# A change to a kernel

A Trainium2 kernel in Tile for eight cores. Each change is traced through the code before it is run; then its result is given, and at the end why.

## The inputs

The reference program's inputs, by name, type and shape, before any split over the cores:

~~~text
x: bfloat16 [16, 192, 64, 64]
L0_conv_ln1_w: bfloat16 [192]
L0_conv_ln1_b: bfloat16 [192]
L0_conv_in_proj_w: bfloat16 [384, 192]
L0_conv_in_proj_b: bfloat16 [384]
L0_conv_dw_k: bfloat16 [192, 1, 3, 3]
L0_conv_le_k: bfloat16 [192, 1, 3, 3]
L0_conv_decay_logits: bfloat16 [4, 192]
L0_conv_mix_logits: bfloat16 [4, 192]
L0_conv_input_scale: bfloat16 [4, 192]
L0_conv_bn_w: bfloat16 [192]
L0_conv_bn_b: bfloat16 [192]
L0_conv_out_proj_w: bfloat16 [192, 192]
L0_conv_out_proj_b: bfloat16 [192]
L0_conv_ln2_w: bfloat16 [192]
L0_conv_ln2_b: bfloat16 [192]
L0_conv_fc1_w: bfloat16 [768, 192]
L0_conv_fc1_b: bfloat16 [768]
L0_conv_fc2_w: bfloat16 [192, 768]
L0_conv_fc2_b: bfloat16 [192]
L1_conv_w1: bfloat16 [48, 192]
L1_conv_gamma: bfloat16 [48]
L1_conv_beta: bfloat16 [48]
L1_conv_running_mean: bfloat16 [48]
L1_conv_running_var: bfloat16 [48]
L1_conv_w2: bfloat16 [1728, 48]
L1_conv_b2: bfloat16 [1728]
L1_conv_bias: bfloat16 [192]
~~~

## The kernel

This version passes the check below. Parts that the changes do not touch are left out, as marked.

~~~python
import numpy as np
import concourse.bass as bass
from concourse import mybir
from concourse.libnrt import PhysicalAddress, get_fabric, logical_to_physical_core_id
BF = mybir.dt.bfloat16
F32 = mybir.dt.float32
AF = mybir.ActivationFunctionType
O = mybir.AluOpType
AX = mybir.AxisListType
C, C2, HID, NPIX = 192, 384, 768, 4096
PRE = "L0_conv_"
def input_shard_spec():
    return {}
def view(ap, off, dims):
    return bass.AP(tensor=ap.tensor, offset=ap.offset + off, ap=[list(ap.ap[0])] + [list(d) for d in dims])
def dram(t, off, dims):
    return bass.AP(tensor=t.tensor if hasattr(t, "tensor") else t, offset=off, ap=[list(d) for d in dims])
def const_table():
    t = np.zeros((128, 176), np.float32)
    t[:, 0:128] = np.eye(128)
    t[:64, 128] = 1
    t[64:, 129] = 1
# ... lines 23 to 36 left out
PERIOD_A1 = """
    ip0:0 sm:3 xna:1 ip1:0 r:3 GT0:0 xnb:1 Pt0:0 bc:2 GT1:0 sb:5 Pt1:0 ip2:0 bs:2 sa:5 ip3:0 GT2:0 st:4
    Pt2:0 Pt3:0 GT3:0
"""
# ... lines 41 to 43 left out
PERIOD = """
    fa0:0 GA1:1 opA0:1 G0:0 fb0:0 x1A0:1 opA1:1 G1:0 X2A1:-1 oC0:-1 x1A1:1 t1:-2 oC1:-1 X2A0:-1 sA0:1
    opC:1 sA1:1 X2C:-1 fa1:0 t2:-2 pl:-1 hb:-1 x1C:1 sC:1 up:-1 tr0:2 G2:0 us:-1 c2:-2 bu:-1 fb1:0
    fc2A0:0 halo:-1 G3:0 stats:1 fc2A1:0 GA0:2 sm:1 fa2:0 c1:-2 rr:1 fc2A2:0 G4:0 fb2:0 gc:-1 gate:-1
    bcA0:1 G5:0 bcC:1 nA0:1 fc2A3:0 nC:1 taps:-1 fc2A4:0 wA:-1 bcA1:1 t0:-1 fc2A5:0 nA1:1 tr1:2 c0:-1
"""
TAPS = ((0, 0), (0, 1), (0, 2), (1, 0))
def mask_of(a, b):
    return get_fabric().get_dma_mask(a.rid, int(a.se_id), b.rid, int(b.se_id))
def kernel(tc, ins, outs):
    nc = tc.nc
    V, S, T, G, SY = nc.vector, nc.scalar, nc.tensor, nc.gpsimd, nc.sync
    out = outs[0][:, :, :, :].rearrange("b c h w -> b c (h w)")
    x = ins["x"][:, :, :, :].rearrange("b c h w -> b c (h w)")
    P = lambda n: ins[PRE + n]
    Q = lambda n: ins["L1_conv_" + n]
    def mm(o, l, r, start=True, stop=True):
        T.matmul(o, l, r, start=start, stop=stop, skip_group_check=True)
    pid = nc.partition_id()
    table = nc.inline_tensor(const_table())
    pools = {}
    def openp(name, kind="sb", **kw):
        c = (tc.sbuf_pool if kind == "sb" else tc.psum_pool)(name=name, bufs=1, reuse_waits="tile", **kw)
        p = c.__enter__()
        pools[name] = c
        return p
    def closep(name):
        pools.pop(name).__exit__(None, None, None)
    def tl(pool, shape, dt, name, bufs=1):
        return pool.tile(shape, dt, name=name, tag=name, bufs=bufs)
    cst = openp("cst")
    pA = openp("pA", side="right")
    cf = tl(cst, [128, 176], F32, "cf")
    G.dma_start(cf[:], table[:])
    cb = tl(cst, [128, 176], BF, "cb")
    V.tensor_copy(cb[:], cf[:])
    ident, identf = cb[:, 0:128], cf[:, 0:128]
    ones_b = cb[:, 168:169]
    Pt = tl(pA, [128, 96, 2, 66], BF, "Pt")
    GT = tl(pA, [128, 8, 3, 32, 2, 8], BF, "GT")
    S1 = [tl(pA, [128, 32 * 198], BF, f"S1_{i}") for i in range(2)]
    S2a = [tl(pA, [128, 2, 16 * 132], BF, f"S2a_{i}") for i in range(2)]
    S2d = [tl(pA, [128, 2, 16 * 128], BF, f"S2d_{i}") for i in range(2)]
    SVs = {}
    G.memset(Pt[:, :, :, 0:1], 0.0)
    G.memset(Pt[:, :, :, 65:66], 0.0)
    D1 = nc.dram_tensor("D1", [64 + C * 198 + 64], BF, kind="Internal")
    D2a = nc.dram_tensor("D2a", [64 + C * 132 + 64], BF, kind="Internal")
    D2d = nc.dram_tensor("D2d", [C * 128 + 64], BF, kind="Internal")
    DV = nc.dram_tensor("DV", [96 * 512], BF, kind="Internal")
    WTA = tl(cst, [128, 2, 2, 96], BF, "WTA")
    WTB = tl(cst, [128, 2, 2, 96], BF, "WTB")
    G.memset(WTB[64:128], 0.0)
    pf = tl(cst, [96, 2, 14], F32, "pf")
    wk = openp("wk", side="right")
    wloads = []
    def ldw(**kw):
        wloads.append(lambda: SY.dma_start(**kw))
    wo_raw = tl(wk, [96, 2, C], BF, "wo_raw")
    ldw(out=wo_raw[:], in_=P("out_proj_w")[:, :].rearrange("(b p) c -> p b c", p=96))
    f2raw = tl(wk, [96, 2, HID], BF, "f2raw")
    ldw(out=f2raw[:], in_=P("fc2_w")[:, :].rearrange("(b p) c -> p b c", p=96))
    f1raw = tl(wk, [128, 6, C], BF, "f1raw")
    ldw(out=f1raw[:], in_=P("fc1_w")[:, :].rearrange("(b p) c -> p b c", p=128))
    lw = tl(wk, [128, C], BF, "lw")
    lb = tl(wk, [128, C], BF, "lb")
    ldw(out=lw[:], in_=dram(P("ln2_w")[:], 0, [[0, 128], [1, C]]))
    ldw(out=lb[:], in_=dram(P("ln2_b")[:], 0, [[0, 128], [1, C]]))
    bi = tl(wk, [6, 128], BF, "bi")
    ldw(out=bi[:], in_=P("fc1_b")[:].rearrange("(b p) -> b p", p=128))
    w1r = tl(wk, [48, 256], BF, "w1r")
    ldw(out=w1r[:, 0:C], in_=Q("w1")[:, :])
    rows = tl(wk, [7, C], BF, "rows")
    for k, v in enumerate((P("out_proj_b"), P("fc2_b"), Q("bias"))):
        ldw(out=rows[k:k + 1], in_=v[:].unsqueeze(0))
    lrow = tl(wk, [4, 48], BF, "lrow")
    for k, n in enumerate(("gamma", "beta", "running_mean", "running_var")):
        ldw(out=lrow[k:k + 1], in_=Q(n)[:].unsqueeze(0))
    w2v = Q("w2")[:, :].rearrange("(c k) r -> c k r", k=9)
    b2v = Q("b2")[:].rearrange("(c k) -> c k", k=9)
    w2r = tl(wk, [128, 2, 4, 48], BF, "w2r")
    b2r = tl(wk, [128, 2, 4], BF, "b2r")
    ldw(out=w2r[:, 0], in_=w2v[0:128, 0:4])
    ldw(out=b2r[:, 0], in_=b2v[0:128, 0:4])
    for i in range(2):
        ldw(out=w2r[64 * i:64 * i + 64, 1], in_=w2v[128:192, 0:4])
        ldw(out=b2r[64 * i:64 * i + 64, 1], in_=b2v[128:192, 0:4])
    xs = openp("xs")
    psA = openp("psA", "ps")
    chunks = [(i, cidx) for i in range(2) for cidx in range(4)]
    xbuf = {}
    def load_x(n):
        i, cidx = chunks[n]
        xa = tl(xs, [128, 1024], BF, "xa", 7)
        xb = tl(xs, [128, 1024], BF, "xb", 7)
        sl = slice(cidx * 1024, cidx * 1024 + 1024)
        SY.dma_start(out=xa[:], in_=x[bass.ds(pid * 2 + i, 1), 0:128, sl].rearrange("o c t -> (o c) t"))
        SY.dma_start(out=xb[:], in_=x[bass.ds(pid * 2 + i, 1), 128:192, sl].to_broadcast([2, 64, 1024]))
        xbuf[n] = (xa, xb)
    load_x(0)
# ... lines 144 to 148 left out
    SY.dma_start(out=prm[8:12], in_=P("input_scale")[:, :])
    SY.dma_start(out=prm[12:13], in_=P("bn_w")[:].unsqueeze(0))
    SY.dma_start(out=prm[13:14], in_=P("bn_b")[:].unsqueeze(0))
    kt = tl(xs, [96, 2, 2, 9], BF, "kt")
    SY.dma_start(out=kt[:, 0], in_=P("dw_k")[:, :, :, :].rearrange("(h j) o a b -> j h (o a b)", j=96))
# ... lines 154 to 156 left out
    for k, n in enumerate(("ln1_w", "ln1_b")):
        S.dma_start(out=ln[:, 0, k:k + 1], in_=P(n)[0:128].unsqueeze(1))
        S.dma_start(out=ln[0:64, 1, k:k + 1], in_=P(n)[128:192].unsqueeze(1))
    brow = tl(xs, [65, C2], BF, "brow")
    S.dma_start(out=brow[64:65], in_=P("in_proj_b")[:].unsqueeze(0))
    for n in range(2, 7):
        load_x(n)
    for f in wloads:
        f()
    def inproj_weights():
# ... lines 167 to 169 left out
        jw = tl(xs, [128, 2], BF, "jw")
        V.tensor_scalar(jw[:, 0:1], lnf[:, 0:1], -1.0 / C, None, O.mult)
        V.tensor_scalar(jw[0:64, 1:2], lnf[0:64, 1:2], -1.0 / C, None, O.mult)
        dA = tl(xs, [128, 128], BF, "dA")
        dB = tl(xs, [64, 64], BF, "dB")
        V.tensor_scalar(dA[:], ident, lnf[:, 0:1], None, O.mult)
        V.tensor_scalar(dB[:], ident[0:64, 0:64], lnf[0:64, 1:2], None, O.mult)
        ra = tl(xs, [128, C2], BF, "ra")
        rb = tl(xs, [64, C2], BF, "rb")
        pa_ = tl(psA, [128, 2, 1024], BF, "bc")
        for b in range(3):
            T.transpose(pa_[:, 0, b * 128:b * 128 + 128], wraw[:, b, 0:128], ident)
        for b in range(3):
            T.transpose(pa_[0:64, 1, b * 128:b * 128 + 128], wraw[:, b, 128:192], ident)
        S.activation(ra[:], pa_[:, 0, 0:C2], AF.Copy, bias=0.0, scale=1.0)
        S.activation(rb[:], pa_[0:64, 1, 0:C2], AF.Copy, bias=0.0, scale=1.0)
        wst.update(dA=dA, dB=dB, jw=jw, ra=ra, rb=rb)
    wst = {}
    def WT_fold():
        dA, dB, jw, ra, rb = (wst[k] for k in ("dA", "dB", "jw", "ra", "rb"))
        po = tl(psA, [128, 4, 256], F32, "ip", 2)
        po = po[:].rearrange("p a b -> p (a b)")
        oA, oB = po[:, 0:C2], po[:, 512:512 + C2]
# ... lines 193 to 201 left out
    def WT_evac():
        oA, oB = wst["oA"], wst["oB"]
        V.tensor_copy(WTA[:], oA.rearrange("p (t h j) -> p h t j", t=2, h=2))
        S.activation(WTB[0:64], oB[0:64].rearrange("p (t h j) -> p h t j", t=2, h=2), AF.Copy, bias=0.0, scale=1.0)
        V.tensor_tensor(WTB[64:65], oB[64:65].rearrange("p (t h j) -> p h t j", t=2, h=2),
                        brow[64:65].rearrange("p (t h j) -> p h t j", t=2, h=2), O.add)
# ... lines 208 to 223 left out
        sm = tl(xs, [96, 2], F32, "sm")
# ... lines 225 to 227 left out
    def decay_tables():
        th, ti, ex, sm = (dk[k] for k in ("th", "ti", "ex", "sm"))
# ... lines 230 to 237 left out
        HV = xs.tile([96, 2, 2, 128], F32, name="HV", tag="HV", bufs=1)
# ... lines 239 to 254 left out
        HB = tl(xs, [96, 2, 128], BF, "HB")
        V.tensor_copy(HB[:], HV[:, 0])
        HW = tl(xs, [96, 128, 2, 2], BF, "HW")
# ... lines 258 to 281 left out
    def load_S1(q):
        k = q % 2
        SY.dma_start(out=S1[k][:], in_=dram(D1[:], 64 + 1 + 32 * q * 198, [[96 * 198, 2], [-1, 64], [1, 32 * 198]]))
    def load_S2(q):
        k = q % 2
        for h in range(2):
            c0 = 96 * h + 32 * q
            SY.dma_start(out=S2a[k][:, h], in_=dram(D2a[:], 64 + 1 + c0 * 132, [[16 * 132, 2], [-1, 64], [1, 16 * 132]]))
            SY.dma_start(out=S2d[k][:, h], in_=dram(D2d[:], 63 + c0 * 128, [[16 * 128, 2], [-1, 64], [1, 16 * 128]]))
    def load_SV(g):
        SVs[g] = tl(pA, [128, 8, 256], BF, "SV", 4)
        SY.dma_start(out=SVs[g][:], in_=dram(DV[:], g * 8 * 512, [[2, 128], [512, 8], [1, 256]]))
# ... lines 294 to 297 left out
    def small_var(st, n, eps, pool):
        t1 = tl(pool, [128, n], F32, "lt1", 2)
        V.tensor_scalar(t1[:], st[:, 0], 1.0 / C, None, O.mult)
        V.tensor_tensor(t1[:], t1[:], t1[:], O.mult)
        V.scalar_tensor_tensor(t1[:], st[:, 1], 1.0 / C, t1[:], O.mult, O.subtract)
        V.tensor_scalar(t1[:], t1[:], 0.0, eps, O.max, O.add)
        return t1
    def small_pow(t1, n, out_bf):
        G.tensor_tensor(out_bf, t1, cf[:, 169:170].to_broadcast([128, n]), O.pow)
    def small_r(st, n, eps, out_bf, pool):
        small_pow(small_var(st, n, eps, pool)[:], n, out_bf)
    def chunk(n):
        ops, t = {}, {}
        i, cidx = chunks[n]
        def op(f):
            ops[f.__name__] = f
            return f
        @op
        def sa():
            t["sa"] = tl(xs, [128, 1024], BF, "sa", 3)
            xa = xbuf[n][0]
            V.tensor_tensor(t["sa"][:], xa[:], xa[:], O.mult)
        @op
        def sb():
            xb = xbuf[n][1]
            V.tensor_tensor(xb[64:128], xb[64:128], xb[64:128], O.mult)
        @op
        def st():
            xa, xb = xbuf[n]
            p = t["st"] = tl(psA, [128, 2, 8], F32, "st")
            first = True
            for k, a in enumerate((xa, t["sa"])):
                for blk in range(8):
                    mm(p[:, k, blk:blk + 1], a[:, blk * 128:blk * 128 + 128], ones_b, start=first)
                    first = False
            for blk in range(8):
                mm(p[:, :, blk], xb[:, blk * 128:blk * 128 + 128], cb[:, 166:168], start=False)
        @op
        def sm():
            t["var"] = small_var(t["st"], 8, 1e-6, xs)
        @op
        def r():
            t["r"] = tl(xs, [128, 8], BF, "r", 3)
            small_pow(t["var"][:], 8, t["r"][:])
        @op
        def bc():
            p = t["bc"] = tl(psA, [128, 1024], F32, "bc")
            for blk in range(8):
                mm(p[:, blk * 128:blk * 128 + 128], t["r"][:, blk:blk + 1].to_broadcast([128, 128]), ident)
        @op
        def bs():
            t["bs"] = tl(xs, [128, 1024], BF, "bs", 2)
            S.activation(t["bs"][:], t["bc"][:], AF.Copy, bias=0.0, scale=1.0)
        @op
        def xna():
            t["xna"] = tl(xs, [128, 1024], BF, "xna", 2)
            V.tensor_tensor(t["xna"][:], xbuf[n][0][:], t["bs"][:], O.mult)
        @op
        def xnb_():
            V.tensor_tensor(xnb[n % 2][0:64, :], xbuf[n][1][0:64, :], t["bs"][0:64, :], O.mult)
        ops["xnb"] = xnb_
        def block(b4):
            h0 = cidx * 16 + b4 * 4
            def ip():
                p = t[f"ip{b4}"] = tl(psA, [128, 4, 256], F32, "ip", 2)
                for rr in range(4):
                    tk = slice((b4 * 4 + rr) * 64, (b4 * 4 + rr) * 64 + 64)
                    for h in range(2):
                        mm(p[64 * h:64 * h + 64, rr, 0:192], t["xna"][:, tk], WTA[:, h].rearrange("p t j -> p (t j)"), start=True, stop=False)
                    for h in range(2):
                        mm(p[64 * h:64 * h + 64, rr, 0:192], xnb[n % 2][:, tk], WTB[:, h].rearrange("p t j -> p (t j)"), start=False)
            def gt():
                S.activation(GT[:, h0 // 8, :, :, i, h0 % 8:h0 % 8 + 4].rearrange("p q j r -> p (q j) r"),
                             t[f"ip{b4}"][:, :, 96:192].rearrange("p r j -> p j r"), AF.Sigmoid, bias=0.0, scale=1.0)
            def pt():
                S.activation(Pt[:, :, i, 1 + h0:5 + h0], t[f"ip{b4}"][:, :, 0:96].rearrange("p r j -> p j r"), AF.Copy, bias=0.0, scale=1.0)
            ops[f"ip{b4}"], ops[f"GT{b4}"], ops[f"Pt{b4}"] = ip, gt, pt
        for b4 in range(4):
            block(b4)
        return ops
    WO = tl(cst, [96, 2, C], BF, "WO")
    F1A = tl(cst, [128, 768], BF, "F1A")
    F1C = tl(cst, [128, 768], BF, "F1C")
    F2 = tl(cst, [128, 6, C], BF, "F2")
    f1b = tl(cst, [128, 6], F32, "f1b")
    W1 = tl(cst, [128, 2, 48], F32, "W1")
    B2f = tl(cst, [128, 2, 4], F32, "B2f")
    vec = tl(cst, [128, 2, 3], F32, "vec")
    W2 = tl(cst, [48, 2, 4, 128], BF, "W2")
    lf = tl(cst, [48, 4], F32, "lf")
    wf = tl(xs, [128, 6, 256], BF, "wf")
    fs = tl(xs, [128, 6], F32, "fs")
    ft = xs.tile([128, 3, C], F32, name="ft", tag="HV", bufs=1)
    def fold_bias(k):
        sl = slice(3 * k, 3 * k + 3)
        V.tensor_tensor(ft[:], f1raw[:, sl], lb[:].unsqueeze(1).to_broadcast([128, 3, C]), O.mult)
        V.tensor_reduce(f1b[:, sl], ft[:], AX.X, O.add)
    def fold_w(k):
        sl = slice(3 * k, 3 * k + 3)
        V.tensor_tensor(ft[:], f1raw[:, sl], lw[:].unsqueeze(1).to_broadcast([128, 3, C]), O.mult)
        V.tensor_reduce(fs[:, sl], ft[:], AX.X, O.add)
        V.tensor_scalar(fs[:, sl], fs[:, sl], 1.0 / C, None, O.mult)
        V.tensor_tensor(wf[:, sl, 0:C], ft[:], fs[:, sl].unsqueeze(2).to_broadcast([128, 3, C]), O.subtract)
        G.tensor_copy(wf[:, sl, 192:256], wf[:, sl, 128:192])
    def w_f1(dst, o):
        t_ = tl(psA, [128, 768], BF, "wpA")
        for b in range(6):
            T.transpose(t_[:, 128 * b:128 * b + 128], wf[:, b, o:o + 128], ident)
        S.activation(dst[:], t_[:], AF.Copy, bias=0.0, scale=1.0)
    def w_f2(m3):
        t_ = tl(psA, [128, 3, C], BF, "wpA")
        for m in range(3):
            for b in range(2):
                o = (m3 * 3 + m) * 128
                T.transpose(t_[:, m, 96 * b:96 * b + 96], f2raw[:, b, o:o + 128], ident[0:96, 0:96])
        S.activation(F2[:, 3 * m3:3 * m3 + 3], t_[:], AF.Copy, bias=0.0, scale=1.0)
    def w_misc():
        t_ = tl(psA, [96, 2, C], BF, "wpA")
        for h in range(2):
            for b in range(2):
                T.transpose(t_[:, h, 96 * b:96 * b + 96], wo_raw[:, b, 96 * h:96 * h + 96], ident[0:96, 0:96])
        S.activation(WO[:], t_[:], AF.Copy, bias=0.0, scale=1.0)
    def w_small():
        G.tensor_copy(w1r[:, 192:256], w1r[:, 128:192])
        t_ = tl(psA, [128, 256], BF, "wpA")
        for h in range(2):
            T.transpose(t_[:, 48 * h:48 * h + 48], w1r[:, 128 * h:128 * h + 128], ident[0:48, 0:48])
        T.transpose(t_[:, 96:102], bi[:], ident[0:6, 0:6])
        T.transpose(t_[:, 112:115], rows[0:3, 0:128], ident[0:3, 0:3])
        for i in range(2):
            T.transpose(t_[64 * i:64 * i + 64, 120:123], rows[0:3, 128:192], ident[0:3, 0:3])
        T.transpose(t_[0:48, 128:132], lrow[:], ident[0:4, 0:4])
        V.tensor_copy(W1[:], t_[:, 0:96].rearrange("p (a b) -> p a b", a=2))
        V.tensor_tensor(f1b[:], f1b[:], t_[:, 96:102], O.add)
        V.tensor_copy(vec[:], t_[:, 112:128].rearrange("p (a b) -> p a b", a=2)[:, :, 0:3])
        V.tensor_copy(lf[:], t_[0:48, 128:132])
        V.tensor_copy(B2f[:], b2r[:])
        V.tensor_scalar(lf[:, 3:4], lf[:, 3:4], 1e-5, None, O.add)
        G.tensor_tensor(lf[:, 3:4], lf[:, 3:4], cf[0:48, 169:170], O.pow)
        V.tensor_tensor(lf[:, 0:1], lf[:, 0:1], lf[:, 3:4], O.mult)
        V.tensor_tensor(lf[:, 2:3], lf[:, 2:3], lf[:, 0:1], O.mult)
        V.tensor_tensor(lf[:, 1:2], lf[:, 1:2], lf[:, 2:3], O.subtract)
        V.tensor_scalar(lf[:, 0:1], lf[:, 0:1], 1.0 / NPIX, None, O.mult)
    def w_w2():
        for h in range(2):
            t_ = tl(psA, [48, 4, 128], BF, "wpA")
            for k in range(4):
                T.transpose(t_[:, k], w2r[:, h, k], ident)
            V.tensor_copy(W2[:, h], t_[:])
    wpieces = [lambda: fold_bias(0), lambda: fold_bias(1), lambda: fold_w(0), lambda: fold_w(1),
               lambda: w_f1(F1A, 0), lambda: w_f1(F1C, 128), lambda: w_f2(0), lambda: w_f2(1), w_misc, w_small, w_w2]
    order = tc.manual_schedule(engines={mybir.EngineType.PE, mybir.EngineType.Activation, mybir.EngineType.DVE})
    order.__enter__()
    cks = [chunk(n) for n in range(8)]
    def run(*names):
        for w in names:
            k, n = w.split(":")
            cks[int(n)].pop(k)()
    run("sb:0", "sa:0")
    inproj_weights()
    run("st:0", "sm:0", "r:0")
    WT_fold()
    run("sb:1", "sa:1")
    WT_evac()
    run("bc:0", "bs:0", "st:1", "sm:1", "r:1")
    decay_acts()
    run("xna:0", "xnb:0", "sb:2", "sa:2", "st:2", "sm:2", "r:2", "bc:1", "bs:1")
    warm0 = tl(xs, [4, 4], F32, "warm0")
    S.activation(warm0[:], cf[0:4, 0:4], AF.Sigmoid, bias=0.0, scale=1.0)
    run("sb:3", "sa:3", "st:3", "sb:4", "sa:4")
    period = [(k, int(o)) for k, o in (w.split(":") for w in PERIOD_A1.split())]
    for n in range(8):
        for k, o in period:
            if n + o < 8 and k in cks[n + o]:
                cks[n + o].pop(k)()
        if n == 0:
            load_x(7)
            decay_tables()
            load_S1(0)
            load_S2(0)
            for g in range(4):
                load_SV(g)
        if n == 1:
            load_S1(1)
            load_S2(1)
        if n >= 1:
            for _ in range(2):
                if wpieces:
                    wpieces.pop(0)()
    closep("psA")
    closep("xs")
    rx = openp("rx")
    RX = tl(rx, [128, 8, 3, 512], BF, "RX")
    GS = tl(rx, [96, 8, 4], F32, "GS")
    UG = tl(rx, [48, 8, 8, 2], F32, "UG")
    HR = tl(rx, [128, 8, 192], BF, "HR")
    land = nc.dram_tensor("land", [8, 7, 128, 1536], BF, kind="Internal")
    G.memset(HR[:], 0.0)
    with tc.collective(replica_groups=[list(range(8))], shared_outs=[RX[:], GS[:], UG[:], HR[:], land[:]], sems=3 + 1 + 26) as cc:
        sem_a, sem_g, sem_u, sem_h, sem_f = cc.sems[0:3], cc.sems[3], cc.sems[4:12], cc.sems[12:20], cc.sems[20:30]
        a2 = openp("a2")
        ps2 = openp("ps2", "ps")
        tmps = [tl(a2, [128, 2, 4, 2, 66], BF, f"tmp{i}") for i in range(3)]
        for t in tmps:
            G.memset(t[:, :, :, :, 0:1], 0.0)
            G.memset(t[:, :, :, :, 65:66], 0.0)
        Rst = tl(a2, [128, 3, 16], F32, "Rst")
        c1s, c2s, tvs, trs = {}, {}, {}, {}
        def conv1(g):
            q, g4 = divmod(g, 4)
            k = q % 2
            c1 = tl(ps2, [128, 2, 4, 2, 64], F32, "c1")
            for s in range(4):
                for dh in range(3):
                    for half in range(2):
                        for par in range(2):
                            jq = 16 * par + 4 * g4 + s
                            o = (jq * 3 + dh) * 66
                            hs = slice(64 * half, 64 * half + 64)
                            mm(c1[64 * par:64 * par + 64, half, s], S1[k][hs, o:o + 64],
                               Pt[hs, 32 * q + jq, :, dh:dh + 64], start=(s == 0 and dh == 0), stop=(dh == 2))
            c1s[g] = c1
        def ev1(g):
            S.activation(tmps[g % 3][:, :, :, :, 1:65].rearrange("p a s i h -> p (a s i) h"),
                         c1s.pop(g)[:].rearrange("p a s i h -> p (a s i) h"), AF.Copy, bias=0.0, scale=1.0)
        def ev2(g):
            tr_ = trs[g] = tl(a2, [128, 8, 128], BF, "tr", 2)
            G.tensor_copy(tr_[:].rearrange("p a (h i) -> p a h i", i=2), view(tmps[g % 3][:], 130, [[132, 8], [-1, 64], [-66, 2]]))
        def trans(g):
            tp = tl(ps2, [128, 8, 128], BF, "tp")
            for k in range(8):
                T.transpose(tp[:, k], trs[g][:, k], ident)
            tvs[g] = tp
        def tv(g):
            t_ = tl(a2, [128, 8, 128], BF, "tv", 2)
            V.tensor_copy(t_[:], tvs[g][:])
            tvs[g] = t_
        def vert(g):
            t_, c2, sv = tvs.pop(g), c2s[g], SVs.pop(g)
            for s in range(4):
                for par in range(2):
                    for half in range(2):
                        mm(view(c2[64 * half:64 * half + 64, par, s], 0, [[1, 64], [64, 2]]), t_[:, 4 * half + s, 64 * par:64 * par + 64],
                           view(sv[:], (par * 4 + s) * 256 + half, [[4, 64], [2, 2]]), start=False, stop=True)
        def conv2(g):
# ... lines 543 to 546 left out
            for s in range(4):
                jl = 4 * g4 + s
                for dh in range(3):
                    for par in range(2):
                        for half in range(2):
                            pr = slice(64 * par, 64 * par + 64)
                            if dh == 1:
                                w = S2d[k][pr, half, jl * 128:jl * 128 + 64]
# ... lines 555 to 559 left out
        def mixed(g):
            q, g4 = divmod(g, 4)
            c2 = c2s.pop(g)
            for par in range(2):
                j0 = 16 * par + 4 * g4
                gv = GT[:, :, q, j0:j0 + 4].rearrange("p k s i e -> p (s i) k e")
                V.tensor_tensor(gv, c2[:, par].rearrange("p s i (k e) -> p (s i) k e", k=8), gv, O.mult)
            gv = GT[:, :, q].rearrange("p k (a j) i e -> p a k (j i e)", a=2)[:, :, :, 64 * g4:64 * g4 + 64]
            return gv
        def square(gv):
            sq = tl(a2, [128, 2, 8, 64], BF, "sq", 3)
            S.activation(sq[:], gv, AF.Square, bias=0.0, scale=1.0)
            return gv, sq
        def bnstat(g, gv, sq):
            q, g4 = divmod(g, 4)
            sp = tl(ps2, [128, 512], F32, "sp")
            for t in range(4):
                stt, par = divmod(t, 2)
                mm(sp[32 * t:32 * t + 32, :], cb[:, 128:160], gv[:, par] if stt == 0 else sq[:, par])
            V.tensor_reduce(Rst[:, q, 4 * g4:4 * g4 + 4], sp[:].rearrange("p (k s e) -> p s k e", k=8, s=4), AX.XY, O.add)
        sqd = {}
        def group(g):
            def sq():
                sqd[g] = square(sqd[g])
            def mx():
                sqd[g] = mixed(g)
            def bn():
                bnstat(g, *sqd.pop(g))
            return dict(conv1=lambda: conv1(g), ev1=lambda: ev1(g), ev2=lambda: ev2(g), trans=lambda: trans(g), tv=lambda: tv(g),
                        conv2=lambda: conv2(g), vert=lambda: vert(g), mixed=mx, sq=sq, bn=bn)
        groups = [group(g) for g in range(12)]
        period = [(k, int(o)) for k, o in (w.split(":") for w in PERIOD_A2.split())]
# ... lines 592 to 598 left out
                if k == "vert" and g + 4 < 12:
                    load_SV(g + 4)
                if k == "conv1" and g == 3:
                    load_S1(2)
                if k == "conv2" and g == 3:
                    load_S2(2)
                if k == "mixed" and g % 4 == 3:
                    q = g // 4
                    cc.remote_dma_broadcast_einops(RX[:, :, q], GT[:, :, q].rearrange("p k j i e -> p k (j i e)"),
                                                   remote_sem=sem_a[q], rearrange="R p S f -> S p R f")
        R2 = tl(a2, [128, 3, 2, 16], F32, "R2")
        for par in range(2):
            V.tensor_scalar(R2[:, :, par], Rst[:], cf[:, 164 + par:165 + par], None, O.mult)
        bp = tl(ps2, [96, 4], F32, "sp")
        mm(bp[:], R2[:].rearrange("p q a j -> p (q a j)"), cf[:, 160:164])
        bs = tl(rx, [96, 4], F32, "bs")
        V.tensor_copy(bs[:], bp[:])
        cc.remote_dma_broadcast_einops(GS[:], bs[:], remote_sem=sem_g, repeat="R p f -> S p R f")
        warm = tl(rx, [4, 4], F32, "warm")
        S.activation(warm[:], cf[0:4, 0:4], AF.Gelu, bias=0.0, scale=1.0)
        bna = tl(rx, [96, 2], F32, "bna")
        bnb = tl(rx, [96, 2], F32, "bnb")
        closep("ps2")
        closep("a2")
        closep("wk")
        closep("pA")
        def bn_coefficients():
            cc.wait_inc(sem_g, 16, acquire=[GS[:]])
            me = tl(rx, [96, 4], F32, "me")
            V.tensor_reduce(me[:], GS[:].rearrange("p r j -> p j r"), AX.X, O.add)
            V.tensor_scalar(me[:], me[:], 1.0 / 65536, None, O.mult)
            va = tl(rx, [96, 2], F32, "va")
            V.tensor_tensor(va[:], me[:, 0:2], me[:, 0:2], O.mult)
            V.tensor_tensor(va[:], me[:, 2:4], va[:], O.subtract)
            V.tensor_scalar(va[:], va[:], 0.0, 1e-5, O.max, O.add)
            G.tensor_tensor(va[:], va[:], cf[0:96, 169:170].to_broadcast([96, 2]), O.pow)
            V.tensor_tensor(bna[:], va[:], pf[:, :, 12], O.mult)
            V.tensor_tensor(bnb[:], me[:, 0:2], bna[:], O.mult)
            V.tensor_tensor(bnb[:], pf[:, :, 13], bnb[:], O.subtract)
        pb = openp("pb")
        psB = openp("psB", "ps")
        for q in range(3):
            cc.wait_inc(sem_a[q], 16, acquire=[RX[:, :, q]])
        X2A = [tl(pb, [128, 2, 9, 66], BF, f"X2A{i}") for i in range(2)]
        X2C = [tl(pb, [128, 9, 66], BF, f"X2C{i}") for i in range(2)]
        for t in X2A:
            G.memset(t[:, :, :, 0:1], 0.0)
            G.memset(t[:, :, :, 65:66], 0.0)
        for t in X2C:
            G.memset(t[:, :, 0:1], 0.0)
            G.memset(t[:, :, 65:66], 0.0)
        xbs = {}
        OTs = {}
        def xload(r):
            xA = tl(pb, [128, 2, 512], BF, f"xA{r}")
            xC = tl(pb, [128, 512], BF, f"xC{r}")
            ts_ = bass.ds(pid * 512, 512)
            SY.dma_start(out=xA[:], in_=x[2 * r:2 * r + 2, 0:128, ts_].rearrange("i c t -> c i t"))
            for i in range(2):
                SY.dma_start(out=xC[64 * i:64 * i + 64], in_=x[2 * r + i, 128:192, ts_])
            xbs[r] = (xA, xC)
        def superstep(r):
            ops, tiles = {}, {}
            XA, XC = X2A[r % 2], X2C[r % 2]
            xA, xC = xbs[r]
            def op(f):
                ops[f.__name__] = f
                return f
            def sb(name, shape, dt=BF, bufs=2):
                if name not in tiles:
                    tiles[name] = tl(pb, shape, dt, name, bufs)
                return tiles[name]
            def ps(name, shape, dt=F32, tag="fr", bufs=2):
                tiles[name] = tl(psB, shape, dt, tag, bufs)
                return tiles[name]
            get = tiles.__getitem__
            hw = lambda a: a.rearrange("p (h w) -> p h w", h=8)
            def image(i):
                def tr():
                    tp = ps(f"tp{i}", [96, 8, 128], BF)
                    for h in range(8):
                        for q in range(3):
                            T.transpose(tp[32 * q:32 * q + 32, h], view(RX[:, r, q], i * 8 + h, [[16, 32]]), ident)
                def GA():
                    tp = get(f"tp{i}")
                    ga = sb(f"GA{i}", [96, 2, 512], BF, 3)
                    for half in range(2):
                        S.activation(hw(ga[:, half]), tp[:, :, 64 * half:64 * half + 64],
                                     AF.Gelu, bias=bnb[:, half:half + 1], scale=bna[:, half:half + 1])
                def opA():
                    po = ps(f"po{i}", [128, 512])
                    for half in range(2):
                        mm(po[:], WO[:, half, 0:128], get(f"GA{i}")[:, half], start=half == 0, stop=half == 1)
                def x1A():
                    V.scalar_tensor_tensor(sb(f"x1A{i}", [128, 512], BF, 3)[:], get(f"po{i}")[:], vec[:, 0, 0:1], xA[:, i], O.add, O.add)
                def sA():
                    S.activation(sb(f"sA{i}", [128, 512])[:], get(f"x1A{i}")[:], AF.Square, bias=0.0, scale=1.0)
                def bcA():
                    bA = ps(f"bA{i}", [128, 512])
                    for b in range(4):
                        mm(bA[:, 128 * b:128 * b + 128], get(f"rr{i}")[:, b:b + 1].to_broadcast([128, 128]), ident)
                def nA():
                    V.tensor_tensor(sb(f"nA{i}", [128, 512])[:], get(f"x1A{i}")[:], get(f"bA{i}")[:], O.mult)
                def X2A_():
                    V.scalar_tensor_tensor(XA[:, i, 1:9, 1:65], hw(get("oA")[:, i]), vec[:, 0, 1:2], hw(get(f"x1A{i}")[:]), O.add, O.add,
                                           accum_out=sb("pl", [128, 5], F32)[:, i:i + 1])
                for n, f in dict(tr=tr, GA=GA, opA=opA, x1A=x1A, sA=sA, bcA=bcA, nA=nA, X2A=X2A_).items():
# ... lines 706 to 709 left out
            def opC():
                pc = ps("pc", [128, 512])
                for half in range(2):
                    for i in range(2):
                        mm(pc[64 * i:64 * i + 64], WO[:, half, 128:192], get(f"GA{i}")[:, half], start=half == 0, stop=half == 1)
            @op
            def x1C():
                V.scalar_tensor_tensor(sb("x1C", [128, 512], BF, 3)[:], get("pc")[:], vec[:, 1, 0:1], xC[:], O.add, O.add)
            @op
            def sC():
                V.tensor_tensor(sb("sC", [128, 512])[:], get("x1C")[:], get("x1C")[:], O.mult)
            @op
            def stats():
                st = ps("st", [128, 2, 2, 4])
                first = True
                for i in range(2):
                    for k, a in enumerate((get(f"x1A{i}"), get(f"sA{i}"))):
                        for b in range(4):
                            mm(st[:, k, i, b:b + 1], a[:, 128 * b:128 * b + 128], ones_b, start=first)
                            first = False
                for k, c in enumerate((get("x1C"), get("sC"))):
                    for b in range(4):
                        mm(st[:, k, :, b], c[:, 128 * b:128 * b + 128], cb[:, 166:168], start=False)
            @op
            def sm():
                tiles["var"] = small_var(get("st")[:].rearrange("p k i b -> p k (i b)"), 8, 1e-6, pb)
            @op
            def rr():
                for i in range(2):
                    small_pow(get("var")[:, 4 * i:4 * i + 4], 4, sb(f"rr{i}", [128, 4])[:])
            @op
            def bcC():
                bC = ps("bC", [128, 512])
                for b in range(4):
                    for i in range(2):
                        mm(bC[64 * i:64 * i + 64, 128 * b:128 * b + 128], get(f"rr{i}")[:, b:b + 1].to_broadcast([128, 64]), ident)
            @op
            def nC():
                V.tensor_tensor(sb("nC", [128, 512])[:], get("x1C")[:], get("bC")[:], O.mult)
            def pair(p):
                m0, m1 = 2 * p, 2 * p + 1
                def fa():
                    h0 = ps(f"h{m0}", [128, 2, 512], F32, "hp")
                    h1 = ps(f"h{m1}", [128, 2, 512], F32, "hp")
                    for i in range(2):
                        mm(h0[:, i], F1A[:, 128 * m0:128 * m0 + 128], get(f"nA{i}")[:], start=True, stop=False)
                    for m, h, st in ((m0, h0, False), (m1, h1, True)):
                        for i in range(2):
                            sl = slice(64 * i, 64 * i + 64)
                            mm(h[:, i], F1C[sl, 128 * m:128 * m + 128], get("nC")[sl], start=st, stop=not st)
                def fb():
                    for i in range(2):
                        mm(get(f"h{m1}")[:, i], F1A[:, 128 * m1:128 * m1 + 128], get(f"nA{i}")[:], start=False, stop=True)
# ... lines 763 to 765 left out
            def slab(m):
                def act():
                    S.activation(sb("H", [128, 6, 2, 512])[:, m], get(f"h{m}")[:], AF.Gelu, bias=f1b[:, m:m + 1], scale=1.0)
                def fc2A():
                    oA = ps("oA", [128, 2, 512], F32, "A", 1) if m == 0 else get("oA")
                    for i in range(2):
                        mm(oA[:, i], F2[:, m, 0:128], get("H")[:, m, i], start=m == 0, stop=m == 5)
                ops[f"G{m}"], ops[f"fc2A{m}"] = act, fc2A
            for m in range(6):
                slab(m)
            def oC(h):
                o = ps("oC", [128, 512]) if h == 0 else get("oC")
                for m in range(3 * h, 3 * h + 3):
                    for i in range(2):
                        mm(o[64 * i:64 * i + 64], F2[:, m, 128:192], get("H")[:, m, i], start=m == 0, stop=m == 5)
            ops["oC0"], ops["oC1"] = lambda: oC(0), lambda: oC(1)
            def X2C_():
                V.scalar_tensor_tensor(XC[:, 1:9, 1:65], hw(get("oC")[:]), vec[:, 1, 1:2], hw(get("x1C")[:]), O.add, O.add,
                                       accum_out=sb("pl", [128, 5], F32)[:, 2:3])
            ops["X2C"] = X2C_
            @op
            def pl():
                V.tensor_scalar(get("pl")[:, 3:5], cf[:, 166:168], get("pl")[:, 2:3], None, O.mult)
            @op
            def up():
                u = ps("up", [48, 2])
                mm(u[:], W1[:, 0], get("pl")[:, 0:2], start=True, stop=False)
                mm(u[:], W1[:, 1], get("pl")[:, 3:5], start=False, stop=True)
            @op
            def us():
                V.tensor_copy(sb("us", [48, 2], F32)[:], get("up")[:])
            @op
            def bu():
                cc.remote_dma_broadcast_einops(UG[:, r], get("us")[:], remote_sem=sem_u[r], repeat="R p f -> S p R f")
            @op
            def hb():
                h = sb("hb", [128, 3, 64])
                G.tensor_copy(h[:, 0:2], XA[:, :, 8, 1:65])
                G.tensor_copy(h[:, 2], XC[:, 8, 1:65])
            @op
            def halo():
                comm(None, r, get("hb"))
            @op
            def gc():
                G.tensor_copy(XA[:, :, 0, 1:65], HR[:, r, 0:128].rearrange("p (i w) -> p i w", i=2))
                G.tensor_copy(XC[:, 0, 1:65], HR[:, r, 128:192])
            @op
            def gate():
                tf, tt = sb("tf", [48, 2], F32), sb("tt", [48, 2])
                cc.wait_inc(sem_u[r], 16, acquire=[UG[:, r]])
                V.tensor_reduce(tf[:], UG[:, r].rearrange("p k i -> p i k"), AX.X, O.add)
                V.tensor_scalar(tf[:], tf[:], lf[:, 0:1], lf[:, 1:2], O.mult, O.add)
                V.tensor_scalar(tt[:], tf[:], 0.0, None, O.max)
            @op
            def taps():
                wp = ps("wp", [128, 2, 4, 2])
                for h in range(2):
                    for k in range(4):
                        mm(wp[:, h, k], W2[:, h, k], get("tt")[:])
            @op
            def wA():
                a, c, wp = sb("wA", [128, 4, 2], F32), sb("wC", [128, 4], F32), get("wp")
                V.tensor_tensor(a[:], wp[:, 0], B2f[:, 0].unsqueeze(2).to_broadcast([128, 4, 2]), O.add)
                for i in range(2):
                    sl = slice(64 * i, 64 * i + 64)
                    V.tensor_tensor(c[sl], wp[sl, 1, :, i], B2f[sl, 1], O.add)
            def operands(o):
                if o < 2:
                    return XA[:, o], get("wA")[:, :, o], vec[:, 0, 2:3]
                return XC[:], get("wC")[:], vec[:, 1, 2:3]
            done = []
            def conv(o):
                def first():
                    X, wv, b = operands(o)
                    S.activation(hw(sb(f"ac{o}", [128, 512], F32)[:]), X[:, 0:8, 0:64], AF.Identity, bias=b, scale=wv[:, 0:1])
                def rest():
                    X, wv, b = operands(o)
                    a, ot = hw(get(f"ac{o}")[:]), sb(f"OT{o}", [128, 512])
                    for k in (1, 2, 3):
                        dh, dw = TAPS[k]
                        V.scalar_tensor_tensor(a if k < 3 else hw(ot[:]), X[:, dh:dh + 8, dw:dw + 64], wv[:, k:k + 1], a, O.mult, O.add)
                    done.append(o)
                    if len(done) == 3:
                        OTs[r] = [get(f"OT{j}") for j in range(3)]
                        comm(r, None, None)
                if r < 7:
                    ops[f"t{o}"], ops[f"c{o}"] = first, rest
# ... lines 853 to 855 left out
            def conv_pe():
                for o in range(3):
                    X, wv, b = operands(o)
                    dg = sb(f"dg{o}", [128, 4, 128], BF, 1)
                    for k in range(4):
                        V.tensor_scalar(dg[:, k], ident, wv[:, k:k + 1], None, O.mult)
                    cp = ps("cp", [128, 512])
                    for k, (dh, dw) in enumerate(TAPS):
                        mm(cp[:], dg[:, k], X[:, dh:dh + 8, dw:dw + 64], start=k == 0, stop=k == 3)
                    S.activation(sb(f"OT{o}", [128, 512])[:], cp[:], AF.Identity, bias=b, scale=1.0)
                OTs[r] = [get(f"OT{j}") for j in range(3)]
                comm(r, None, None)
            return ops
        pending = []
        def store(send, sem, pa, images, os=(0, 1, 2)):
            OT = OTs[send]
            if sem is not None:
                cc.wait_inc(sem, len(os) * sum(bin(mask_of(pa[k], pa[0])).count("1") for k in range(1, 8)),
                            acquire=[land[send, :, :, 512 * os[0]:512 * os[-1] + 512]])
# ... lines 875 to 884 left out
        def comm(send, halo, hb):
            parts = [] if send is None else [(0, 1, 2)] if send < 7 else [(0,), (1,), (2,)]
            late = send is not None and send >= 5
            todo = []
            if halo is not None:
                todo = list(pending)
                pending.clear()
            elif not late:
                pending.append(send)
            for arm in tc.SwitchCoreId([mybir.EngineType.Pool, mybir.EngineType.SP], n=128):
                r = arm.logical % 8
                base = arm.logical - r
                pa = [PhysicalAddress.from_phys(logical_to_physical_core_id(base + k)) for k in range(8)]
                if halo is not None and r < 7:
                    m = mask_of(pa[r], pa[r + 1])
                    cc.remote_dma(HR[:, halo], hb[:].rearrange("p a w -> p (a w)"), remote_sem=sem_h[halo],
                                  pid=pa[r + 1].pnc, routing_id=pa[r + 1].rid, dma_engine_mask=m)
                if r > 0:
                    for n, os in enumerate(parts):
                        m = mask_of(pa[r], pa[0])
                        for o in os:
                            cc.remote_dma(land[send, r - 1, :, 512 * o:512 * o + 512], OTs[send][o][:], remote_sem=sem_f[send + n],
                                          pid=pa[0].pnc, routing_id=pa[0].rid, dma_engine_mask=m)
                else:
                    for k in todo:
                        edge = OTs[k][1][0:1, 0:2]
                        G.tensor_copy(edge, edge)
                        store(k, None, pa, (1,))
                    for n, os in enumerate(parts):
                        store(send, sem_f[send + n], pa, (0, 1) if late else (0,), os)
                if halo is not None and r > 0:
                    cc.wait_inc(sem_h[halo], bin(mask_of(pa[r - 1], pa[r])).count("1"), acquire=[HR[:, halo]])
        for r in range(8):
            xload(r)
        steps = [superstep(r) for r in range(8)]
        steps[0].pop("tr0")()
        steps[0].pop("tr1")()
        bn_coefficients()
        period = [(n, int(o)) for n, o in (w.split(":") for w in PERIOD.split())]
        offs = [o for _, o in period]
        for r in range(-max(offs), 8 - min(offs)):
            for n, o in period:
                if 0 <= r + o < 8 and n in steps[r + o]:
                    steps[r + o][n]()
        steps[7]["conv_pe"]()
        order.__exit__(None, None, None)
        closep("psB")
        closep("pb")
    closep("rx")
    closep("cst")
~~~

## The check

Each version is built for the chip and then run in the instruction-level simulator with its race detector on. The run must end, and the outputs must be finite and agree with the reference within bounds. A version can fail by a data race, a semaphore race, a deadlock, NaN or inf, wrong values, a read of memory that it has not written, or a refusal by the build. The simulator fills memory that was never written with NaN and refuses most reads of bytes that still belong to an earlier tile. Tile gives a tile its slot at its first write; tiles of one tag take their slots in the order in which the code first writes them, while other ready work may be reordered; a deadlock over slots is found when the kernel is built.

## Change 1, to the kernel above

~~~diff
--- before.py
+++ after.py
@@ -72,6 +72,7 @@
     def tl(pool, shape, dt, name, bufs=1):
         return pool.tile(shape, dt, name=name, tag=name, bufs=bufs)
     cst = openp("cst")
+    wk = openp("wk", side="right")
     pA = openp("pA", side="right")
     cf = tl(cst, [128, 176], F32, "cf")
     G.dma_start(cf[:], table[:])
@@ -95,7 +96,6 @@
     WTB = tl(cst, [128, 2, 2, 96], BF, "WTB")
     G.memset(WTB[64:128], 0.0)
     pf = tl(cst, [96, 2, 14], F32, "pf")
-    wk = openp("wk", side="right")
     wloads = []
     def ldw(**kw):
         wloads.append(lambda: SY.dma_start(**kw))
@@ -385,67 +385,6 @@
     vec = tl(cst, [128, 2, 3], F32, "vec")
     W2 = tl(cst, [48, 2, 4, 128], BF, "W2")
     lf = tl(cst, [48, 4], F32, "lf")
-    wf = tl(xs, [128, 6, 256], BF, "wf")
-    fs = tl(xs, [128, 6], F32, "fs")
-    ft = xs.tile([128, 3, C], F32, name="ft", tag="HV", bufs=1)
-    def fold_bias(k):
-        sl = slice(3 * k, 3 * k + 3)
-        V.tensor_tensor(ft[:], f1raw[:, sl], lb[:].unsqueeze(1).to_broadcast([128, 3, C]), O.mult)
-        V.tensor_reduce(f1b[:, sl], ft[:], AX.X, O.add)
-    def fold_w(k):
-        sl = slice(3 * k, 3 * k + 3)
-        V.tensor_tensor(ft[:], f1raw[:, sl], lw[:].unsqueeze(1).to_broadcast([128, 3, C]), O.mult)
-        V.tensor_reduce(fs[:, sl], ft[:], AX.X, O.add)
-        V.tensor_scalar(fs[:, sl], fs[:, sl], 1.0 / C, None, O.mult)
-        V.tensor_tensor(wf[:, sl, 0:C], ft[:], fs[:, sl].unsqueeze(2).to_broadcast([128, 3, C]), O.subtract)
-        G.tensor_copy(wf[:, sl, 192:256], wf[:, sl, 128:192])
-    def w_f1(dst, o):
-        t_ = tl(psA, [128, 768], BF, "wpA")
-        for b in range(6):
-            T.transpose(t_[:, 128 * b:128 * b + 128], wf[:, b, o:o + 128], ident)
-        S.activation(dst[:], t_[:], AF.Copy, bias=0.0, scale=1.0)
-    def w_f2(m3):
-        t_ = tl(psA, [128, 3, C], BF, "wpA")
-        for m in range(3):
-            for b in range(2):
-                o = (m3 * 3 + m) * 128
-                T.transpose(t_[:, m, 96 * b:96 * b + 96], f2raw[:, b, o:o + 128], ident[0:96, 0:96])
-        S.activation(F2[:, 3 * m3:3 * m3 + 3], t_[:], AF.Copy, bias=0.0, scale=1.0)
-    def w_misc():
-        t_ = tl(psA, [96, 2, C], BF, "wpA")
-        for h in range(2):
-            for b in range(2):
-                T.transpose(t_[:, h, 96 * b:96 * b + 96], wo_raw[:, b, 96 * h:96 * h + 96], ident[0:96, 0:96])
-        S.activation(WO[:], t_[:], AF.Copy, bias=0.0, scale=1.0)
-    def w_small():
-        G.tensor_copy(w1r[:, 192:256], w1r[:, 128:192])
-        t_ = tl(psA, [128, 256], BF, "wpA")
-        for h in range(2):
-            T.transpose(t_[:, 48 * h:48 * h + 48], w1r[:, 128 * h:128 * h + 128], ident[0:48, 0:48])
-        T.transpose(t_[:, 96:102], bi[:], ident[0:6, 0:6])
-        T.transpose(t_[:, 112:115], rows[0:3, 0:128], ident[0:3, 0:3])
-        for i in range(2):
-            T.transpose(t_[64 * i:64 * i + 64, 120:123], rows[0:3, 128:192], ident[0:3, 0:3])
-        T.transpose(t_[0:48, 128:132], lrow[:], ident[0:4, 0:4])
-        V.tensor_copy(W1[:], t_[:, 0:96].rearrange("p (a b) -> p a b", a=2))
-        V.tensor_tensor(f1b[:], f1b[:], t_[:, 96:102], O.add)
-        V.tensor_copy(vec[:], t_[:, 112:128].rearrange("p (a b) -> p a b", a=2)[:, :, 0:3])
-        V.tensor_copy(lf[:], t_[0:48, 128:132])
-        V.tensor_copy(B2f[:], b2r[:])
-        V.tensor_scalar(lf[:, 3:4], lf[:, 3:4], 1e-5, None, O.add)
-        G.tensor_tensor(lf[:, 3:4], lf[:, 3:4], cf[0:48, 169:170], O.pow)
-        V.tensor_tensor(lf[:, 0:1], lf[:, 0:1], lf[:, 3:4], O.mult)
-        V.tensor_tensor(lf[:, 2:3], lf[:, 2:3], lf[:, 0:1], O.mult)
-        V.tensor_tensor(lf[:, 1:2], lf[:, 1:2], lf[:, 2:3], O.subtract)
-        V.tensor_scalar(lf[:, 0:1], lf[:, 0:1], 1.0 / NPIX, None, O.mult)
-    def w_w2():
-        for h in range(2):
-            t_ = tl(psA, [48, 4, 128], BF, "wpA")
-            for k in range(4):
-                T.transpose(t_[:, k], w2r[:, h, k], ident)
-            V.tensor_copy(W2[:, h], t_[:])
-    wpieces = [lambda: fold_bias(0), lambda: fold_bias(1), lambda: fold_w(0), lambda: fold_w(1),
-               lambda: w_f1(F1A, 0), lambda: w_f1(F1C, 128), lambda: w_f2(0), lambda: w_f2(1), w_misc, w_small, w_w2]
     order = tc.manual_schedule(engines={mybir.EngineType.PE, mybir.EngineType.Activation, mybir.EngineType.DVE})
     order.__enter__()
     cks = [chunk(n) for n in range(8)]
@@ -480,10 +419,6 @@
         if n == 1:
             load_S1(1)
             load_S2(1)
-        if n >= 1:
-            for _ in range(2):
-                if wpieces:
-                    wpieces.pop(0)()
     closep("psA")
     closep("xs")
     rx = openp("rx")
@@ -620,7 +555,6 @@
         bnb = tl(rx, [96, 2], F32, "bnb")
         closep("ps2")
         closep("a2")
-        closep("wk")
         closep("pA")
         def bn_coefficients():
             cc.wait_inc(sem_g, 16, acquire=[GS[:]])
@@ -647,6 +581,65 @@
         for t in X2C:
             G.memset(t[:, :, 0:1], 0.0)
             G.memset(t[:, :, 65:66], 0.0)
+        wf = tl(pb, [128, 6, 256], BF, "wf")
+        fs = tl(pb, [128, 6], F32, "fs")
+        ft = tl(pb, [128, 3, C], F32, "ft")
+        def fold_bias(k):
+            sl = slice(3 * k, 3 * k + 3)
+            V.tensor_tensor(ft[:], f1raw[:, sl], lb[:].unsqueeze(1).to_broadcast([128, 3, C]), O.mult)
+            V.tensor_reduce(f1b[:, sl], ft[:], AX.X, O.add)
+        def fold_w(k):
+            sl = slice(3 * k, 3 * k + 3)
+            V.tensor_tensor(ft[:], f1raw[:, sl], lw[:].unsqueeze(1).to_broadcast([128, 3, C]), O.mult)
+            V.tensor_reduce(fs[:, sl], ft[:], AX.X, O.add)
+            V.tensor_scalar(fs[:, sl], fs[:, sl], 1.0 / C, None, O.mult)
+            V.tensor_tensor(wf[:, sl, 0:C], ft[:], fs[:, sl].unsqueeze(2).to_broadcast([128, 3, C]), O.subtract)
+            G.tensor_copy(wf[:, sl, 192:256], wf[:, sl, 128:192])
+        def w_f1(dst, o):
+            t_ = tl(psB, [128, 768], BF, "hp", 2)
+            for b in range(6):
+                T.transpose(t_[:, 128 * b:128 * b + 128], wf[:, b, o:o + 128], ident)
+            S.activation(dst[:], t_[:], AF.Copy, bias=0.0, scale=1.0)
+        def w_f2(m3):
+            t_ = tl(psB, [128, 3, C], BF, "hp", 2)
+            for m in range(3):
+                for b in range(2):
+                    o = (m3 * 3 + m) * 128
+                    T.transpose(t_[:, m, 96 * b:96 * b + 96], f2raw[:, b, o:o + 128], ident[0:96, 0:96])
+            S.activation(F2[:, 3 * m3:3 * m3 + 3], t_[:], AF.Copy, bias=0.0, scale=1.0)
+        def w_misc():
+            t_ = tl(psB, [96, 2, C], BF, "hp", 2)
+            for h in range(2):
+                for b in range(2):
+                    T.transpose(t_[:, h, 96 * b:96 * b + 96], wo_raw[:, b, 96 * h:96 * h + 96], ident[0:96, 0:96])
+            S.activation(WO[:], t_[:], AF.Copy, bias=0.0, scale=1.0)
+        def w_small():
+            G.tensor_copy(w1r[:, 192:256], w1r[:, 128:192])
+            t_ = tl(psB, [128, 256], BF, "hp", 2)
+            for h in range(2):
+                T.transpose(t_[:, 48 * h:48 * h + 48], w1r[:, 128 * h:128 * h + 128], ident[0:48, 0:48])
+            T.transpose(t_[:, 96:102], bi[:], ident[0:6, 0:6])
+            T.transpose(t_[:, 112:115], rows[0:3, 0:128], ident[0:3, 0:3])
+            for i in range(2):
+                T.transpose(t_[64 * i:64 * i + 64, 120:123], rows[0:3, 128:192], ident[0:3, 0:3])
+            T.transpose(t_[0:48, 128:132], lrow[:], ident[0:4, 0:4])
+            V.tensor_copy(W1[:], t_[:, 0:96].rearrange("p (a b) -> p a b", a=2))
+            V.tensor_tensor(f1b[:], f1b[:], t_[:, 96:102], O.add)
+            V.tensor_copy(vec[:], t_[:, 112:128].rearrange("p (a b) -> p a b", a=2)[:, :, 0:3])
+            V.tensor_copy(lf[:], t_[0:48, 128:132])
+            V.tensor_copy(B2f[:], b2r[:])
+            V.tensor_scalar(lf[:, 3:4], lf[:, 3:4], 1e-5, None, O.add)
+            G.tensor_tensor(lf[:, 3:4], lf[:, 3:4], cf[0:48, 169:170], O.pow)
+            V.tensor_tensor(lf[:, 0:1], lf[:, 0:1], lf[:, 3:4], O.mult)
+            V.tensor_tensor(lf[:, 2:3], lf[:, 2:3], lf[:, 0:1], O.mult)
+            V.tensor_tensor(lf[:, 1:2], lf[:, 1:2], lf[:, 2:3], O.subtract)
+            V.tensor_scalar(lf[:, 0:1], lf[:, 0:1], 1.0 / NPIX, None, O.mult)
+        def w_w2():
+            for h in range(2):
+                t_ = tl(psB, [48, 4, 128], BF, "hp", 2)
+                for k in range(4):
+                    T.transpose(t_[:, k], w2r[:, h, k], ident)
+                V.tensor_copy(W2[:, h], t_[:])
         xbs = {}
         OTs = {}
         def xload(r):
@@ -919,16 +912,28 @@
         steps = [superstep(r) for r in range(8)]
         steps[0].pop("tr0")()
         steps[0].pop("tr1")()
+        w_misc()
+        fold_w(0)
+        w_f2(0)
+        w_f2(1)
         bn_coefficients()
+        fold_w(1)
+        fold_bias(0)
+        fold_bias(1)
+        late = [w_small, w_w2, lambda: w_f1(F1A, 0), lambda: w_f1(F1C, 128)]
         period = [(n, int(o)) for n, o in (w.split(":") for w in PERIOD.split())]
         offs = [o for _, o in period]
         for r in range(-max(offs), 8 - min(offs)):
             for n, o in period:
                 if 0 <= r + o < 8 and n in steps[r + o]:
                     steps[r + o][n]()
+                    if (n, r + o) == ("sm", 0):
+                        for f in late:
+                            f()
         steps[7]["conv_pe"]()
         order.__exit__(None, None, None)
         closep("psB")
         closep("pb")
+        closep("wk")
     closep("rx")
     closep("cst")
~~~

### Trace

1. The diff, hunk by hunk.
- `wk` is opened before `pA` on the right side instead of after it.
- `wf`, `fs`, `ft`, the fold functions and `wpieces` leave phase A, with their use of the `psA` tag `wpA` and of the `HV` slot that `ft` shared.
- The `wpieces.pop(0)()` calls leave the chunk loop.
- `closep("wk")` leaves its place before `closep("pA")`.
- The same functions reappear in the collective block: `wf`, `fs`, `ft` in `pb`, and PSUM tiles in `psB` under tag `hp`, two buffers.
- New call order: `w_misc`, `fold_w(0)`, `w_f2(0)`, `w_f2(1)`, `bn_coefficients`, `fold_w(1)`, `fold_bias(0)`, `fold_bias(1)`. Then `late = [w_small, w_w2, w_f1 F1A, w_f1 F1C]` is called right after the op `sm` of superstep 0.
- `closep("wk")` comes after `closep("pb")`.

2. Pool nesting. On the right side `wk` opens, then `pA`; `pA` closes after `a2`, and `wk` closes last. That is last in, first out. `pb` opens with no side argument, as `rx` does, and closes before `rx`. The nesting is consistent.

3. SBUF space. `wk` per partition: 768 + 3072 + 2304 + 384 + 384 + 256 + 512 + 384 + 96 + 768 + 16, about 9 KB, now alive in phase B. `pb` gains `wf` 3072, `fs` 24 and `ft` 2304. The printed `pb` tiles come to about 106 KB (`H` 24576, eight `xA` 16384, `ac` 12288 and smaller ones), `rx` to about 29 KB, `cst` to about 12 KB. With the additions that is near 162 KB, and the Trainium skill's SBUF page gives about 208 KiB usable. Any tiles in the left-out part of `store` are unseen, but roughly 45 KB is spare. Phase A only loses tiles. Space is not the problem.

4. PSUM space and tag. An `hp` slot is `[128, 2, 512]` F32, 4096 bytes, two banks. The largest new tile is `[128, 768]` BF at 1536 bytes, or `[128, 3, C]` at 1152. `psB` holds `hp` 2×2 banks, `fr` 2×1 and `A` 1×2, eight in all, unchanged. Can the rotation deadlock? Each new tile is filled by transposes and evacuated by ScalarE or VectorE in the same function, before the next one is written. The first `fa` of superstep 0 has offset 0, so it runs at `r = 0`, after all of them. Nothing holds a slot across.

5. Operands. The transposes still take bf16 input into bf16 PSUM tiles with `ident`; the GpSimd instructions (`wf[:, sl, 192:256]`, `w1r[:, 192:256]`, `lf[:, 3:4]`) touch SBUF only. Nothing here is new in legality.

6. Who writes each weight before its first read? The loop starts at `r = -max(offs) = -2`. Superstep 0 meets an op of offset `o` at `r = -o`.
- `WO`: read by `opA0:1` at `r = -1`; written by `w_misc` before the loop.
- `F1A`, `F1C`: read by `fa0:0` at `r = 0`; `late` runs at `r = -1`. Earlier, so fine. They need `wf` for both k: `fold_w(0)` and `fold_w(1)` precede.
- `F2`: `fc2A0:0`; written before the loop.
- `f1b`: `G0:0`; `fold_bias` then the add in `w_small`, both earlier.
- `W1`: `up:-1` at `r = 1`. `lf`: `gate:-1`. `W2` and `B2f`: `taps:-1`, `wA:-1`. All after `late`.
- `vec`: read by `x1A0:1`, `x1A1:1`, `x1C:1`, `X2A`, `X2C` and the conv bias. This needs a closer look.

7. When does `late` run against `x1A0`? At `r = -2` only offset 2 hits superstep 0: `tr0` and `tr1` were popped, so just `GA0`. At `r = -1` the sequence for superstep 0 (offset 1) is `GA1, opA0, x1A0, opA1, x1A1, sA0, opC, sA1, x1C, sC, ..., stats, sm`. Only after `sm` does `(n, r + o) == ("sm", 0)` hold, and `w_small` is called. So `x1A0`, `x1A1` and `x1C` are emitted first.

8. What do they read? `V.scalar_tensor_tensor(sb(f"x1A{i}", ...)[:], get(f"po{i}")[:], vec[:, 0, 0:1], xA[:, i], O.add, O.add)`. The only printed write of `vec` is in `w_small`: `V.tensor_copy(vec[:], t_[:, 112:128]...)`. Could an earlier write exist? The old version wrote it from the same function, popped from `wpieces` during chunks 1 to 6, well before phase B; that call is gone. `vec = tl(cst, [128, 2, 3], F32, "vec")` only declares the tile.

9. Could the schedule put the write first? Both instructions are on VectorE, which is listed in `manual_schedule(engines={PE, Activation, DVE})`, so the order of the code is kept: read at `x1A0`, write later. Also the write comes after the read in program order, so tracking gives at most a write-after-read edge. `x1A0` therefore uses bytes that nothing has filled, on every schedule and on every core. At that time `vec` has had no first write, hence no slot of its own either.

10. Remaining places. `fold_w(0)` and later `fold_w(1)`, `fold_bias` share `ft` and `fs`; VectorE order and tile dependencies cover the reuse. The `f1raw`, `lw`, `lb` loads still run through `wloads`, and `wk` now outlives the readers. No semaphore is added or removed: `bn_coefficients` still waits on `sem_g` by 16. `w_small` reads `f1b` after `fold_bias`. No further fault is seen.

11. Weighing. The space, PSUM and slot checks close. The certain fault is `vec` read by `x1A0` (and `x1A1`, `x1C`) before `w_small` writes it. It would surface as a read of unwritten memory, at the first read. If that read were let through, NaN would follow in `x1A0`, and a builder complaint about a tile without a slot is a less likely form. The forecast is a read of memory never written.

Verdict before the run: it reads memory that it has not written, or goes out of bounds (chance of passing: 3 in 100).

### Result

The version read memory that it had not written, or went out of bounds.

~~~text
concourse.bass_interp.WorkerFailure: Worker process crashed during simulation: 1 (exit code 1), 2 (exit code 1), 3 (exit code 1), 4 (exit code 1), 5 (exit code 1), 7 (exit code 1), 8 (exit code 1)
Worker 1 raised RuntimeError: Attempt to read data for sbuf tensor vec_225 (id: 58) accessed memory that's uninitialized
(The other workers' errors are in this exception's `raised`, and on stderr.)
~~~

## Trying a fix

Steps 7 to 9 already found this fault: `vec_225` is the tile `vec`, first read by `x1A0`, while its sole printed writer, `w_small`, waits for `sm` of superstep 0. Calling `w_small` after `fold_bias(1)`, ahead of the loop, also covers `x1A1`, `x1C` and the `f1b` add.

~~~diff
--- before.py
+++ after.py
@@ -921,5 +921,6 @@
         fold_bias(0)
         fold_bias(1)
-        late = [w_small, w_w2, lambda: w_f1(F1A, 0), lambda: w_f1(F1C, 128)]
+        w_small()
+        late = [w_w2, lambda: w_f1(F1A, 0), lambda: w_f1(F1C, 128)]
         period = [(n, int(o)) for n, o in (w.split(":") for w in PERIOD.split())]
         offs = [o for _, o in period]
~~~

`w_small` now precedes every reader of `vec` in VectorE's kept order, and both halves of `f1b` are filled before its add. Its `hp` tile is evacuated within the function, so no slot stays held and no space is added. `W2`, `F1A` and `F1C` are still written at `r = -1`, ahead of their readers. What remains is a fault hidden behind the crash, perhaps in left-out lines or pool reuse; the printed code shows none. Chance of passing: 88 in 100.

The patched version passed the check.

The run confirms that `w_small` before the loop cures the fault, with the build and slot use accepted; no chip ran the patched version. It gives up part of the deferral: `W1`, `lf`, `B2f` and the `f1b` add also come forward, though only `vec` is read before `sm` of superstep 0. The pass covers the whole version and proves no moved hunk on its own. VectorE's order covers only the readers of `vec` on VectorE: ScalarE also reads it, as `bias=b` in the ops `t0` to `t2` and in `conv_pe`, and those reads follow the write by their tile dependency.

## Why change 1 failed

The rule is that a tile must be written ahead of its earliest reader in the code, here `V.scalar_tensor_tensor` in `x1A0` with `vec[:, 0, 0:1]`. A dependency cannot bring a later write forward past a read. Before the change, `wpieces` ran `w_small` in the chunk loop, ahead of phase B.

A chip would be harmed too: by the code, `x1A0` would add leftover SBUF bytes in place of the output-projection bias.

The trace in hindsight. Steps 7 to 9 decided it: the place of `sm:1` in `PERIOD`, the single printed write of `vec`, and VectorE's kept order. The first result shows that the build accepted the read ahead of the write and the simulator refused it, so step 9's remark about a missing slot did not decide the form of the failure.

Step 3's "about 106 KB" for the printed `pb` tiles is somewhat low: they sum to about 112600 bytes, or 110 KiB, with eight `xA` at 16384 and eight `xC` at 8192. Its "about 9 KB" for `wk` (8944 bytes) holds. Step 10 has `fold_bias` share `fs` as well; it shares only `ft` with `fold_w` and writes its sums to `f1b`. Tiles in the left-out part of `store` stay unseen; the build accepted the space in both versions. The patched version's pass bears out the `hp` rotation of step 4 and shows no second fault behind the first.

To carry over. When one-time setup is moved later into a software-pipelined loop, list every tile the moved function writes and find each one's first reader in the order in which the code emits it, here by the schedule string with its prologue trips, since one function may fill several tiles with different deadlines.
